# Raw Bass kernel for the two-layer adaptive FFN, GRU and routed-expert block, with hand-placed semaphores and the expert work of one chunk hidden under the GRU steps of the next

A Trainium2 kernel in raw Bass, reviewed for correctness before it was run.

## The reference

~~~python
import numpy as np
import jax
import jax.numpy as jnp
def _softmax(x, axis=-1):
    return jax.nn.softmax(x, axis=axis)
def _gelu(x):
    return jax.nn.gelu(x, approximate=True)
def _silu(x):
    return jax.nn.silu(x)
def _sigmoid(x):
    return jax.nn.sigmoid(x)
def _layernorm(x, axis=-1, eps=1e-05):
    m = jnp.mean(x, axis=axis, keepdims=True)
    v = jnp.var(x, axis=axis, keepdims=True)
    return (x - m) / jnp.sqrt(v + eps)
def _scatter_add(tgt, idx, src, axis=0):
    return tgt.at[idx].add(src)
def _segment_sum(src, seg, n):
    return jax.ops.segment_sum(src, seg, n)
kernel_name = 'mk_adaln_ffn_d2_seqx_r8_43008f'
def setup_inputs(seed: int=0):
    np.random.seed(seed)
    _w = jnp.asarray
    def _rec_inputs():
        import jax
        import jax.numpy as jnp
        _rk = jax.random.key(seed)
        x = -0.0003929 + 0.9999 * jax.random.normal(jax.random.fold_in(_rk, 1), (16, 128, 128), jnp.float32)
        _lenS = 128 - jax.random.randint(jax.random.fold_in(_rk, 7), (16,), 0, max(1, 128 // 4) + 1, jnp.int32)
        _lenS2 = 128 - jax.random.randint(jax.random.fold_in(_rk, 8), (16,), 0, max(1, 128 // 4) + 1, jnp.int32)
        fside_Bx1x1024x16_0 = 0.00222621 + 0.99962 * jax.random.normal(jax.random.fold_in(_rk, 11), (16, 1, 128, 16), jnp.float32)
        cond_1024 = -0.00745576 + 0.997402 * jax.random.normal(jax.random.fold_in(_rk, 12), (16, 128), jnp.float32)
        return (x, fside_Bx1x1024x16_0, cond_1024)
    x, fside_Bx1x1024x16_0, cond_1024 = _rec_inputs()
    def _L0_cond_setup():
        import jax, jax.numpy as jnp
        import numpy as np
        B, F_, IN, OUT, R = (32, 64, 128, 128, 16)
        key = jax.random.key(seed)
        ks = jax.random.split(key, 6)
        x = jax.random.normal(ks[0], (B, F_, IN), dtype=jnp.float32)
        u = jax.random.normal(ks[1], (B, 1, OUT, R), dtype=jnp.float32)
        v = jax.random.normal(ks[2], (B, 1, IN, R), dtype=jnp.float32)
        b = jax.random.normal(ks[3], (B, 1, OUT), dtype=jnp.float32)
        lim = 1.0 / np.sqrt(IN)
        W = jax.random.uniform(ks[4], (OUT, IN), minval=-lim, maxval=lim, dtype=jnp.float32)
        fc_bias = jax.random.uniform(ks[5], (OUT,), minval=-lim, maxval=lim, dtype=jnp.float32)
        return {'x': x, 'u': u, 'v': v, 'b': b, 'W': W, 'fc_bias': fc_bias}
    _L0_cond_all = _L0_cond_setup()
    _L0_cond_in = {k: v for k, v in _L0_cond_all.items() if k in ('W', 'fc_bias')}
    del _L0_cond_all
    def _L0_ffn_setup():
        import jax, jax.numpy as jnp
        import numpy as np
        EPS = 1e-05
        def _quantize(W):
            gamma = jnp.mean(jnp.abs(W))
            return jnp.clip(jnp.round(W / (gamma + EPS)), -1.0, 1.0)
        key = jax.random.key(seed)
        k_x, k_w1, k_b1, k_w2, k_b2 = jax.random.split(key, 5)
        n_embd = 128
        d_ff = 4 * n_embd
        B, S = (4, 512)
        bound1 = 1.0 / np.sqrt(n_embd)
        bound2 = 1.0 / np.sqrt(d_ff)
        x = jax.random.normal(k_x, (B, S, n_embd), dtype=jnp.float32)
        W1 = jax.random.uniform(k_w1, (d_ff, n_embd), jnp.float32, -bound1, bound1)
        b1 = jax.random.uniform(k_b1, (d_ff,), jnp.float32, -bound1, bound1)
        W2 = jax.random.uniform(k_w2, (n_embd, d_ff), jnp.float32, -bound2, bound2)
        b2 = jax.random.uniform(k_b2, (n_embd,), jnp.float32, -bound2, bound2)
        return {'x': x, 'W1': W1, 'b1': b1, 'W2': W2, 'b2': b2}
    _L0_ffn_all = _L0_ffn_setup()
    _L0_ffn_in = {k: v for k, v in _L0_ffn_all.items() if k in ('W1', 'b1', 'W2', 'b2')}
    del _L0_ffn_all
    def _L1_cond_setup():
        import jax, jax.numpy as jnp
        import numpy as np
        B, T, C = (64, 64, 128)
        key = jax.random.key(seed)
        ks = jax.random.split(key, 17)
        s_in = 1.0 / np.sqrt(C)
        def lin(kw, kb, fan_in):
            s = 1.0 / np.sqrt(fan_in)
            W = jax.random.uniform(kw, (C, fan_in), jnp.float32, -s, s)
            b = jax.random.uniform(kb, (C,), jnp.float32, -s, s)
            return (W, b)
        Wxz, bxz = lin(ks[0], ks[1], C)
        Whz, bhz = lin(ks[2], ks[3], C)
        Wxr, bxr = lin(ks[4], ks[5], C)
        Whr, bhr = lin(ks[6], ks[7], C)
        Wxh, bxh = lin(ks[8], ks[9], C)
        Whh, bhh = lin(ks[10], ks[11], C)
        Whq, bhq = lin(ks[12], ks[13], C)
        X = jax.random.normal(ks[14], (B, T, C), jnp.float32)
        h0 = jax.random.normal(ks[15], (B, C), jnp.float32)
        return {'X': X, 'h0': h0, 'Wxz': Wxz, 'bxz': bxz, 'Whz': Whz, 'bhz': bhz, 'Wxr': Wxr, 'bxr': bxr, 'Whr': Whr, 'bhr': bhr, 'Wxh': Wxh, 'bxh': bxh, 'Whh': Whh, 'bhh': bhh, 'Whq': Whq, 'bhq': bhq}
    _L1_cond_all = _L1_cond_setup()
    _L1_cond_in = {k: v for k, v in _L1_cond_all.items() if k in ('Wxz', 'bxz', 'Whz', 'bhz', 'Wxr', 'bxr', 'Whr', 'bhr', 'Wxh', 'bxh', 'Whh', 'bhh', 'Whq', 'bhq')}
    del _L1_cond_all
    def _L1_ffn_setup():
        import jax, jax.numpy as jnp
        import numpy as np
        B, K, D = (128, 32, 128)
        E = 32
        H = int(D * 0.25)
        def _rsqrt_uniform(key, shape, d):
            bound = d ** (-0.5)
            return jax.random.uniform(key, shape, jnp.float32, -bound, bound)
        key = jax.random.key(seed)
        ks = jax.random.split(key, 7)
        return {'x': jax.random.normal(ks[0], (B, K, D), jnp.float32), 'router_w': _rsqrt_uniform(ks[1], (E, D), D), 'router_b': _rsqrt_uniform(ks[2], (E,), D), 'weights1': _rsqrt_uniform(ks[3], (E, D, H), H), 'bias1': _rsqrt_uniform(ks[4], (E, H), H), 'weights2': _rsqrt_uniform(ks[5], (E, H, D), D), 'bias2': _rsqrt_uniform(ks[6], (E, D), D)}
    _L1_ffn_all = _L1_ffn_setup()
    _L1_ffn_in = {k: v for k, v in _L1_ffn_all.items() if k in ('router_w', 'router_b', 'weights1', 'bias1', 'weights2', 'bias2')}
    del _L1_ffn_all
    return {'x': x, 'fside_Bx1x1024x16_0': fside_Bx1x1024x16_0, 'cond_1024': cond_1024, 'L0_cond_W': _L0_cond_in['W'], 'L0_cond_fc_bias': _L0_cond_in['fc_bias'], 'L0_ffn_W1': _L0_ffn_in['W1'], 'L0_ffn_b1': _L0_ffn_in['b1'], 'L0_ffn_W2': _L0_ffn_in['W2'], 'L0_ffn_b2': _L0_ffn_in['b2'], 'L1_cond_Wxz': _L1_cond_in['Wxz'], 'L1_cond_bxz': _L1_cond_in['bxz'], 'L1_cond_Whz': _L1_cond_in['Whz'], 'L1_cond_bhz': _L1_cond_in['bhz'], 'L1_cond_Wxr': _L1_cond_in['Wxr'], 'L1_cond_bxr': _L1_cond_in['bxr'], 'L1_cond_Whr': _L1_cond_in['Whr'], 'L1_cond_bhr': _L1_cond_in['bhr'], 'L1_cond_Wxh': _L1_cond_in['Wxh'], 'L1_cond_bxh': _L1_cond_in['bxh'], 'L1_cond_Whh': _L1_cond_in['Whh'], 'L1_cond_bhh': _L1_cond_in['bhh'], 'L1_cond_Whq': _L1_cond_in['Whq'], 'L1_cond_bhq': _L1_cond_in['bhq'], 'L1_ffn_router_w': _L1_ffn_in['router_w'], 'L1_ffn_router_b': _L1_ffn_in['router_b'], 'L1_ffn_weights1': _L1_ffn_in['weights1'], 'L1_ffn_bias1': _L1_ffn_in['bias1'], 'L1_ffn_weights2': _L1_ffn_in['weights2'], 'L1_ffn_bias2': _L1_ffn_in['bias2']}
def reference(x, fside_Bx1x1024x16_0, cond_1024, L0_cond_W, L0_cond_fc_bias, L0_ffn_W1, L0_ffn_b1, L0_ffn_W2, L0_ffn_b2, L1_cond_Wxz, L1_cond_bxz, L1_cond_Whz, L1_cond_bhz, L1_cond_Wxr, L1_cond_bxr, L1_cond_Whr, L1_cond_bhr, L1_cond_Wxh, L1_cond_bxh, L1_cond_Whh, L1_cond_bhh, L1_cond_Whq, L1_cond_bhq, L1_ffn_router_w, L1_ffn_router_b, L1_ffn_weights1, L1_ffn_bias1, L1_ffn_weights2, L1_ffn_bias2):
    import jax
    import jax.numpy as jnp
    def _L0_cond_ref(x, u, v, b, W, fc_bias):
        import jax, jax.numpy as jnp
        import numpy as np
        B, F_, IN, OUT, R = (32, 64, 128, 128, 16)
        inch = x.shape[-1]
        r = v.shape[-1]
        z1 = jnp.einsum('bfi,bir->bfr', x, v[:, 0]) / inch
        z = jnp.einsum('bfr,bor->bfo', z1, u[:, 0]) / r
        y = jnp.einsum('bfi,oi->bfo', x, W) + fc_bias + z + b
        return jax.nn.gelu(y, approximate=False)
    def _L0_ffn_ref(x, W1, b1, W2, b2):
        import jax, jax.numpy as jnp
        import numpy as np
        EPS = 1e-05
        def _quantize(W):
            gamma = jnp.mean(jnp.abs(W))
            return jnp.clip(jnp.round(W / (gamma + EPS)), -1.0, 1.0)
        Wq1 = _quantize(W1)
        Wq2 = _quantize(W2)
        h = jax.nn.relu(jnp.einsum('bsd,fd->bsf', x, Wq1) + b1)
        out = jnp.einsum('bsf,df->bsd', h, Wq2) + b2
        return out
    def _L1_cond_ref(X, h0, Wxz, bxz, Whz, bhz, Wxr, bxr, Whr, bhr, Wxh, bxh, Whh, bhh, Whq, bhq):
        import jax, jax.numpy as jnp
        import numpy as np
        B, T, C = (64, 64, 128)
        Xz = jnp.einsum('btc,hc->tbh', X, Wxz) + bxz
        Xr = jnp.einsum('btc,hc->tbh', X, Wxr) + bxr
        Xh = jnp.einsum('btc,hc->tbh', X, Wxh) + bxh
        def step(H, xs):
            xz, xr, xh = xs
            Z = jax.nn.sigmoid(xz + H @ Whz.T + bhz)
            R = jax.nn.sigmoid(xr + H @ Whr.T + bhr)
            H_tilda = jnp.tanh(xh + R * H @ Whh.T + bhh)
            H_new = Z * H + (1.0 - Z) * H_tilda
            Y = H_new @ Whq.T + bhq
            return (H_new, Y)
        _, Ys = jax.lax.scan(step, h0, (Xz, Xr, Xh))
        return jnp.transpose(Ys, (1, 0, 2))
    def _L1_ffn_ref(x, router_w, router_b, weights1, bias1, weights2, bias2):
        import jax, jax.numpy as jnp
        import numpy as np
        B, K, D = (128, 32, 128)
        E = 32
        H = int(D * 0.25)
        def _rsqrt_uniform(key, shape, d):
            bound = d ** (-0.5)
            return jax.random.uniform(key, shape, jnp.float32, -bound, bound)
        b, k, d = x.shape
        x_flat = x.reshape(-1, d)
        n = x_flat.shape[0]
        logits = x_flat @ router_w.T + router_b
        routed_idx = jnp.argmax(logits, axis=-1)
        def expert_mlp(w1, b1, w2, b2):
            h = jax.nn.relu(x_flat @ w1 + b1)
            return jax.nn.relu(h @ w2 + b2)
        y_all = jax.vmap(expert_mlp)(weights1, bias1, weights2, bias2)
        out_flat = y_all[routed_idx, jnp.arange(n)]
        return out_flat.reshape(b, k, d)
    x = x + _L0_ffn_ref(_L0_cond_ref(x, fside_Bx1x1024x16_0, fside_Bx1x1024x16_0, cond_1024[:, None, :], L0_cond_W, L0_cond_fc_bias), L0_ffn_W1, L0_ffn_b1, L0_ffn_W2, L0_ffn_b2)
    x = x + _L1_ffn_ref(_L1_cond_ref(x, cond_1024, L1_cond_Wxz, L1_cond_bxz, L1_cond_Whz, L1_cond_bhz, L1_cond_Wxr, L1_cond_bxr, L1_cond_Whr, L1_cond_bhr, L1_cond_Wxh, L1_cond_bxh, L1_cond_Whh, L1_cond_bhh, L1_cond_Whq, L1_cond_bhq), L1_ffn_router_w, L1_ffn_router_b, L1_ffn_weights1, L1_ffn_bias1, L1_ffn_weights2, L1_ffn_bias2)
    return x
_drawn_inputs = setup_inputs
def setup_inputs(seed=0):
    import zlib
    import numpy as np
    out = dict(_drawn_inputs(seed))
    spreads = {}
    factors = {'fside_Bx1x1024x16_0': 2.842,
     'L0_ffn_b1': 8.0,
     'L0_ffn_b2': 8.0,
     'L1_cond_Wxz': 8.0,
     'L1_cond_bxz': 8.0,
     'L1_cond_Whz': 8.0,
     'L1_cond_bhz': 8.0,
     'L1_cond_Wxr': 8.0,
     'L1_cond_bxr': 184.841,
     'L1_cond_Whr': 24.315,
     'L1_cond_bhr': 200.0,
     'L1_cond_Wxh': 8.0,
     'L1_cond_bxh': 8.0,
     'L1_cond_Whh': 8.0,
     'L1_cond_bhh': 8.0,
     'L1_cond_Whq': 8.0,
     'L1_cond_bhq': 8.0,
     'L1_ffn_router_w': 8.0,
     'L1_ffn_router_b': 8.0,
     'L1_ffn_weights1': 8.0,
     'L1_ffn_bias1': 54.938,
     'L1_ffn_weights2': 8.0,
     'L1_ffn_bias2': 182.352}
    for name, (base, spread) in spreads.items():
        noise = np.random.default_rng([zlib.crc32(name.encode()), seed]).standard_normal(out[name].shape)
        drawn = base * np.exp(spread * noise) if base else spread * noise
        out[name] = jnp.asarray(drawn.astype(out[name].dtype))
    for name, factor in factors.items():
        out[name] = (out[name] * factor).astype(out[name].dtype)
    return out
~~~

## The kernel

A first version; none has passed the check yet.

The kernel runs the whole block on one core with everything resident in SBUF. It builds a low-rank-corrected weight per batch, applies exact GELU and a ternary FFN, scans a 128-step GRU in eight chunks of sixteen steps, and applies top-1 experts. Routing is done densely: a penalty of -1e30 silences the experts not chosen before the ReLU, and the gate biases and the second expert bias enter through three-way bf16 splits. FFN, projection and expert matmuls fill the gaps in the GRU's serial chain, all eight PSUM banks are assigned by hand, and results leave through a two-slot output buffer.

~~~python
from contextlib import ExitStack
import numpy as np
import concourse.bass as bass
from concourse import mybir
F32 = mybir.dt.float32
BF16 = mybir.dt.bfloat16
U32 = mybir.dt.uint32
ALU = mybir.AluOpType
ACT = mybir.ActivationFunctionType
AX = mybir.AxisListType
B, T, C = 16, 128, 128
R = 16
FF = 4 * C
NF = FF // C
E, HE = 32, 32
NE = E * HE // 128
STEPS = 16
K = T // STEPS
N = STEPS * B
EPS = 1e-5
LOW_RANK_SCALE = 1.0 / (C * R)
OFF = 1e30
V_FC, V_COND, V_B1, V_B2, V_BHQ, V_E1 = 0, 1, 1 + B, 1 + B + NF, 2 + B + NF, 3 + B + NF
NV = V_E1 + NE
WXR, WXZ, WXH, WHR, WHZ, WHH, WHQ = range(7)
GATES = 3
def cols(k, n=N):
    return slice(k * n, (k + 1) * n) if isinstance(k, int) else bass.ds(k * n, n)
def build(nc, xT, vT, early, vectors, ffn, gru, gate_bias, consts, expand, router,
          w1, w2, bias2, outT):
    ctx = ExitStack()
    with ctx:
        def sb(name, shape, dt=F32):
            return ctx.enter_context(nc.sbuf_tensor(name, shape, dt))
        def bank(name):
            return ctx.enter_context(nc.psum_tensor(name, [128, 512], F32))
        def sem(name):
            return ctx.enter_context(nc.semaphore(name))
        x_sb = sb("x_sb", [128, B, T])
        v_sb = sb("v_sb", [R, B, C])
        wt_sb = sb("wt_sb", [128, C])
        vec = sb("vec", [128, NV])
        ffn_sb = sb("ffn_sb", [128, 2, FF])
        gru_sb = sb("gru_sb", [128, 7, C])
        gb_sb = sb("gb_sb", [3, 2, GATES, C])
        const_sb = sb("const_sb", [128, 128 + 96 + 3])
        expand_sb = sb("expand_sb", [E, NE * 128])
        router_sb = sb("router_sb", [128, 2, E])
        w1_sb = sb("w1_sb", [128, NE * 128])
        w2_sb = sb("w2_sb", [128, NE, C])
        b2_sb = sb("b2_sb", [96, C])
        weff = sb("weff", [128, B, C])
        half_bias = sb("half_bias", [128, B])
        y_half = sb("y_half", [128, 4, T])
        erf = sb("erf", [128, 4, T])
        g = sb("g", [128, T * B])
        ones = sb("ones", [128, 128])
        ones3 = sb("ones3", [3, N], BF16)
        asum = sb("asum", [128, 2])
        gam = sb("gam", [128, 2])
        thr = sb("thr", [128, 2])
        nthr = sb("nthr", [128, 2])
        below = sb("below", [128, 2, FF])
        wq = sb("wq", [128, 2, FF])
        gsum = sb("gsum", [3, GATES * C])
        gres = sb("gres", [3, 2, GATES * C])
        gpart = sb("gpart", [3, 3, GATES * C], BF16)
        gpick = sb("gpick", [3, 2, GATES * C], BF16)
        gbias3 = sb("gbias3", [3, GATES * C], BF16)
        ident = sb("ident", [128, 128], BF16)
        expand_off = sb("expand_off", [E, NE * 128], BF16)
        b2res = sb("b2res", [96, 2, C])
        b2part = sb("b2part", [96, 3, C], BF16)
        b2pick = sb("b2pick", [96, 2, C], BF16)
        bias2_3 = sb("bias2_3", [96, C], BF16)
        x1 = sb("x1", [128, T * B])
        hid = sb("hid", [128, 4, N])
        hist = sb("hist", [128, 2, N])
        y_sb = sb("y_sb", [128, N])
        lg = sb("lg", [128, 2, E])
        top = sb("top", [128, 2, 8])
        idx = sb("idx", [128, 2, 8], U32)
        pen = sb("pen", [128, 2, 96], BF16)
        penT = sb("penT", [E, N], BF16)
        maskT = sb("maskT", [96, N], BF16)
        res = sb("res", [128, 2, N])
        r_sb = sb("r_sb", [128, 2, B])
        z_sb = sb("z_sb", [128, 2, B])
        cand = sb("cand", [128, 2, B])
        keep = sb("keep", [128, 2, B])
        rh = sb("rh", [128, 2, B])
        zh = sb("zh", [128, 2, B])
        m = sb("m", [128, 2, B])
        R_bank = [bank("R0"), bank("R1")]
        ZH_bank = [bank("ZH0"), bank("ZH1")]
        F_bank = [bank("F0"), bank("F1")]
        O_bank = bank("O")
        L_bank = bank("L")
        maskT_ps = L_bank[:, 320:320 + N // 2].bitcast(BF16)
        x_in = [sem(f"x_in{i}") for i in range(4)]
        v_in, early_in, vec_in, ffn_in, gru_in = (sem(n) for n in
            ("v_in", "early_in", "vec_in", "ffn_in", "gru_in"))
        gb_in, const_in, expand_in, router_in, w1_in, w2_in, b2_in = (sem(n) for n in
            ("gb_in", "const_in", "expand_in", "router_in", "w1_in", "w2_in", "b2_in"))
        ones_set = sem("ones_set")
        vv_mm, weff_made, y_mm, y_made, erf_made, g_made = (sem(n) for n in
            ("vv_mm", "weff_made", "y_mm", "y_made", "erf_made", "g_made"))
        hb_made, asum_made, gamma_mm, thr_step, below_made, wq_made = (sem(n) for n in
            ("hb_made", "asum_made", "gamma_mm", "thr_step", "below_made", "wq_made"))
        gb_step, b2_step, ident_made, expand_made = (sem(n) for n in
            ("gb_step", "b2_step", "ident_made", "expand_made"))
        ffn_hid_mm, ffn_relu, ffn_out_mm, x1_made = (sem(n) for n in
            ("ffn_hid_mm", "ffn_relu", "ffn_out_mm", "x1_made"))
        proj_mm = sem("proj_mm")
        whq_mm, y2_made, logit_mm, logits_made, top_made, idx_made, pen_made = (sem(n) for n in
            ("whq_mm", "y2_made", "logit_mm", "logits_made", "top_made", "idx_made", "pen_made"))
        turn_mm, masks_made, exp_hid_mm, exp_relu, exp_out_mm, res_made, out_sent = (sem(n) for n in
            ("turn_mm", "masks_made", "exp_hid_mm", "exp_relu", "exp_out_mm", "res_made", "out_sent"))
        r_mm, z_mm, cand_mm = sem("r_mm"), sem("z_mm"), sem("cand_mm")
        r_made, z_made, cand_made = sem("r_made"), sem("z_made"), sem("cand_made")
        rh_made, zh_made, keep_made, m_made, h_made = (sem(n) for n in
            ("rh_made", "zh_made", "keep_made", "m_made", "h_made"))
        block = ctx.enter_context(nc.Block())
        def hist_col(par, t):
            if t < 0:
                par, t = 1 - par, STEPS - 1
            return hist[:, par, t * B:(t + 1) * B]
        @block.sync
        def _(sp):
            sp.dma_start(v_sb[:], vT).then_inc(v_in, 16)
            for i in range(4):
                sp.dma_start(x_sb[:, 4 * i:4 * i + 4, :], xT[:, 4 * i:4 * i + 4, :]).then_inc(x_in[i], 16)
            sp.dma_start(gb_sb[:], gate_bias).then_inc(gb_in, 16)
            sp.dma_start(const_sb[:], consts).then_inc(const_in, 16)
            sp.dma_start(router_sb[:], router).then_inc(router_in, 16)
            sp.dma_start(w2_sb[:], w2).then_inc(w2_in, 16)
            sp.dma_start(b2_sb[:], bias2).then_inc(b2_in, 16)
            def store(f, par):
                sp.wait_ge(res_made, f + 1)
                sp.dma_start(outT[:, cols(f)], res[:, par, :]).then_inc(out_sent, 16)
            for f in range(K):
                store(f, f % 2)
            sp.wait_ge(out_sent, 16 * K)
        @block.gpsimd
        def _(pool):
            nc.gpsimd.memset(ones[:], 1.0).then_inc(ones_set, 1)
            nc.gpsimd.memset(ones3[:], 1.0).then_inc(ones_set, 1)
        @block.scalar
        def _(act):
            act.dma_start(wt_sb[:], early).then_inc(early_in, 16)
            act.dma_start(vec[:], vectors).then_inc(vec_in, 16)
            act.dma_start(ffn_sb[:], ffn).then_inc(ffn_in, 16)
            act.dma_start(gru_sb[:], gru).then_inc(gru_in, 16)
            act.dma_start(expand_sb[:], expand).then_inc(expand_in, 16)
            act.dma_start(w1_sb[:], w1).then_inc(w1_in, 16)
            def ffn_hidden_relu(n, j):
                act.wait_ge(ffn_hid_mm, n * NF + j + 1)
                nc.scalar.activation(hid[:, j, :], F_bank[j % 2][:, 0:N], ACT.Relu,
                                     bias=vec[:, V_B1 + j:V_B1 + j + 1]).then_inc(ffn_relu, 1)
            def y_evacuate(q):
                act.wait_ge(whq_mm, q + 1)
                nc.scalar.activation(y_sb[:], L_bank[:, 0:N], ACT.Identity,
                                     bias=vec[:, V_BHQ:V_BHQ + 1]).then_inc(y2_made, 1)
            def expert_relu(q, c):
                act.wait_ge(exp_hid_mm, q * NE + c + 1)
                nc.scalar.activation(hid[:, c % 4, :], F_bank[c % 2][:, 0:N], ACT.Relu,
                                     bias=vec[:, V_E1 + c:V_E1 + c + 1]).then_inc(exp_relu, 1)
            for i in range(4):
                act.wait_ge(y_made, i + 1)
                if i >= 1:
                    act.wait_ge(g_made, i)
                nc.scalar.activation(erf[:], y_half[:], ACT.Erf, scale=2.0 ** 0.5).then_inc(erf_made, 1)
            for j in range(NF):
                ffn_hidden_relu(0, j)
            def gru_chunk(k, par, experts, ffn):
                for t in range(STEPS):
                    p = t % 2
                    act.wait_ge(r_mm, k * STEPS + t + 1)
                    nc.scalar.activation(r_sb[:, p, :], R_bank[par][:, t * B:(t + 1) * B],
                                         ACT.Sigmoid).then_inc(r_made, 1)
                    act.wait_ge(z_mm, k * STEPS + t + 1)
                    nc.scalar.activation(z_sb[:, p, :], ZH_bank[par][:, t * B:(t + 1) * B],
                                         ACT.Sigmoid).then_inc(z_made, 1)
                    if experts and t == 1:
                        y_evacuate(k - 1)
                    act.wait_ge(cand_mm, k * STEPS + t + 1)
                    nc.scalar.activation(cand[:, p, :], ZH_bank[par][:, N + t * B:N + (t + 1) * B],
                                         ACT.Tanh).then_inc(cand_made, 1)
                    if ffn and t < NF:
                        ffn_hidden_relu(k + 1, t)
                    if experts and 7 <= t < 7 + NE:
                        expert_relu(k - 1, t - 7)
            gru_chunk(0, 0, False, True)
            for k in range(1, K - 1):
                gru_chunk(k, k % 2, True, True)
            gru_chunk(K - 1, (K - 1) % 2, True, False)
            y_evacuate(K - 1)
            for c in range(NE):
                expert_relu(K - 1, c)
        @block.vector
        def _(dve):
            def x1_evacuate(n):
                dve.wait_ge(ffn_out_mm, n + 1)
                nc.vector.scalar_tensor_tensor(
                    out=x1[:, cols(n)].rearrange("p (t b) -> p t b", b=B),
                    in0=O_bank[:, 0:N].rearrange("p (t b) -> p t b", b=B),
                    scalar=vec[:, V_B2:V_B2 + 1],
                    in1=x_sb[:, :, cols(n, STEPS)].rearrange("p b t -> p t b"),
                    op0=ALU.add, op1=ALU.add).then_inc(x1_made, 1)
            def logits(q):
                dve.wait_ge(logit_mm, q + 1)
                nc.vector.tensor_tensor(
                    lg[:], L_bank[:, N:N + 2 * E].rearrange("p (i e) -> p i e", i=2),
                    router_sb[:, 1:2, :].broadcast_to([128, 2, E]), ALU.add).then_inc(logits_made, 1)
            def best_logit(q):
                dve.wait_ge(logits_made, q + 1)
                for i in range(2):
                    nc.vector.max(top[:, i, :], lg[:, i, :]).then_inc(top_made, 1)
            def best_expert(q):
                dve.wait_ge(top_made, 2 * q + 2)
                for i in range(2):
                    nc.vector.max_index(idx[:, i, :], top[:, i, :], lg[:, i, :]).then_inc(idx_made, 1)
            def penalties(q):
                dve.wait_ge(idx_made, 2 * q + 2)
                for i in range(2):
                    nc.vector.tensor_scalar(pen[:, i, :], const_sb[:, 128:224], idx[:, i, 0:1], 1.0,
                                            ALU.is_equal, ALU.subtract).then_inc(pen_made, 1)
            def masks(q):
                dve.wait_ge(turn_mm, q + 1)
                nc.vector.tensor_copy(penT[:], maskT_ps[0:E, :]).then_inc(masks_made, 1)
                nc.vector.tensor_scalar(maskT[:], maskT_ps[0:96, :], 1.0, None, ALU.add).then_inc(masks_made, 1)
            def finish(f, par):
                dve.wait_ge(exp_out_mm, f * NE + NE)
                if not isinstance(f, int) or f >= 2:
                    dve.wait_ge(out_sent, f * 16 - 16)
                nc.vector.scalar_tensor_tensor(out=res[:, par, :], in0=O_bank[:, 0:N], scalar=0.0,
                                               in1=x1[:, cols(f)], op0=ALU.max,
                                               op1=ALU.add).then_inc(res_made, 1)
            dve.wait_ge(vec_in, 16)
            nc.vector.tensor_scalar(half_bias[:], vec[:, V_COND:V_COND + B], vec[:, V_FC:V_FC + 1], 0.5,
                                    ALU.add, ALU.mult).then_inc(hb_made, 1)
            nc.vector.tensor_copy(hist[:, 1, (STEPS - 1) * B:N], vec[:, V_COND:V_COND + B]).then_inc(h_made, 1)
            dve.wait_ge(early_in, 16)
            for i in range(4):
                dve.wait_ge(vv_mm, i + 1)
                nc.vector.scalar_tensor_tensor(
                    out=weff[:, 4 * i:4 * i + 4, :],
                    in0=[F_bank[0], F_bank[1], R_bank[0], R_bank[1]][i][:].rearrange("p (b c) -> p b c", b=4),
                    scalar=LOW_RANK_SCALE,
                    in1=wt_sb[:].rearrange("p (o c) -> p o c", o=1).broadcast_to([128, 4, C]),
                    op0=ALU.mult, op1=ALU.add).then_inc(weff_made, 1)
            dve.wait_ge(ffn_in, 16)
            nc.vector.tensor_reduce(asum[:], ffn_sb[:], AX.X, ALU.add,
                                    apply_absolute_value=True).then_inc(asum_made, 1)
            dve.wait_ge(hb_made, 1)
            for i in range(4):
                dve.wait_ge(y_mm, i + 1)
                if i >= 1:
                    dve.wait_ge(g_made, i)
                nc.vector.scalar_tensor_tensor(
                    out=y_half[:], in0=[ZH_bank[0], ZH_bank[1], O_bank, L_bank][i][:].rearrange("p (b t) -> p b t", b=4),
                    scalar=0.5,
                    in1=half_bias[:, 4 * i:4 * i + 4].rearrange("p (b o) -> p b o", o=1).broadcast_to([128, 4, T]),
                    op0=ALU.mult, op1=ALU.add).then_inc(y_made, 1)
                if i == 0:
                    dve.wait_ge(gamma_mm, 1)
                    nc.vector.tensor_scalar(gam[:], F_bank[0][:, 0:2], 1.0 / (FF * C), EPS,
                                            ALU.mult, ALU.add).then_inc(thr_step, 1)
                    dve.wait_ge(thr_step, 1)
                    nc.vector.tensor_scalar(thr[:], gam[:], 0.5, None, ALU.mult).then_inc(thr_step, 1)
                    nc.vector.tensor_scalar(nthr[:], gam[:], -0.5, None, ALU.mult).then_inc(thr_step, 1)
                    dve.wait_ge(thr_step, 3)
                dve.wait_ge(erf_made, i + 1)
                nc.vector.scalar_tensor_tensor(
                    out=g[:].rearrange("p (t b) -> p b t", b=B)[:, 4 * i:4 * i + 4, :],
                    in0=erf[:], scalar=1.0, in1=y_half[:], op0=ALU.add, op1=ALU.mult).then_inc(g_made, 1)
                if i < 2:
                    nc.vector.tensor_scalar(below[:, i, :], ffn_sb[:, i, :], nthr[:, i:i + 1], None,
                                            ALU.is_lt).then_inc(below_made, 1)
                else:
                    dve.wait_ge(below_made, i - 1)
                    nc.vector.scalar_tensor_tensor(out=wq[:, i - 2, :], in0=ffn_sb[:, i - 2, :],
                                                   scalar=thr[:, i - 2:i - 1], in1=below[:, i - 2, :],
                                                   op0=ALU.is_gt, op1=ALU.subtract).then_inc(wq_made, 1)
            dve.wait_ge(gb_in, 16)
            dve.wait_ge(const_in, 16)
            flat = gb_sb[:].rearrange("p s g c -> p s (g c)")
            nc.vector.tensor_tensor(gsum[:], flat[:, 0, :], flat[:, 1, :], ALU.add).then_inc(gb_step, 1)
            dve.wait_ge(gb_step, 1)
            nc.vector.tensor_copy(gpart[:, 0, :], gsum[:]).then_inc(gb_step, 1)
            dve.wait_ge(gb_step, 2)
            nc.vector.tensor_tensor(gres[:, 0, :], gsum[:], gpart[:, 0, :], ALU.subtract).then_inc(gb_step, 1)
            dve.wait_ge(gb_step, 3)
            nc.vector.tensor_copy(gpart[:, 1, :], gres[:, 0, :]).then_inc(gb_step, 1)
            dve.wait_ge(gb_step, 4)
            nc.vector.tensor_tensor(gres[:, 1, :], gres[:, 0, :], gpart[:, 1, :], ALU.subtract).then_inc(gb_step, 1)
            dve.wait_ge(gb_step, 5)
            nc.vector.tensor_copy(gpart[:, 2, :], gres[:, 1, :]).then_inc(gb_step, 1)
            pick = const_sb[:, 224:227]
            nc.vector.tensor_scalar(gpick[:, 0, :], gpart[:, 0, :], pick[0:3, 0:1], None, ALU.mult).then_inc(gb_step, 1)
            dve.wait_ge(gb_step, 7)
            nc.vector.scalar_tensor_tensor(out=gpick[:, 1, :], in0=gpart[:, 1, :], scalar=pick[0:3, 1:2],
                                           in1=gpick[:, 0, :], op0=ALU.mult, op1=ALU.add).then_inc(gb_step, 1)
            dve.wait_ge(gb_step, 8)
            nc.vector.scalar_tensor_tensor(out=gbias3[:], in0=gpart[:, 2, :], scalar=pick[0:3, 2:3],
                                           in1=gpick[:, 1, :], op0=ALU.mult, op1=ALU.add).then_inc(gb_step, 1)
            x1_evacuate(0)
            def router_constants(t):
                if t == 1:
                    nc.vector.tensor_copy(ident[:], const_sb[:, 0:128]).then_inc(ident_made, 1)
                if t == 2:
                    dve.wait_ge(expand_in, 16)
                    nc.vector.tensor_scalar(expand_off[:], expand_sb[:], OFF, None, ALU.mult).then_inc(expand_made, 1)
                if t == 6:
                    dve.wait_ge(b2_in, 16)
                    nc.vector.tensor_copy(b2part[:, 0, :], b2_sb[:]).then_inc(b2_step, 1)
                if t == 7:
                    dve.wait_ge(b2_step, 1)
                    nc.vector.tensor_tensor(b2res[:, 0, :], b2_sb[:], b2part[:, 0, :], ALU.subtract).then_inc(b2_step, 1)
                if t == 8:
                    dve.wait_ge(b2_step, 2)
                    nc.vector.tensor_copy(b2part[:, 1, :], b2res[:, 0, :]).then_inc(b2_step, 1)
                if t == 9:
                    dve.wait_ge(b2_step, 3)
                    nc.vector.tensor_tensor(b2res[:, 1, :], b2res[:, 0, :], b2part[:, 1, :], ALU.subtract).then_inc(b2_step, 1)
                if t == 10:
                    dve.wait_ge(b2_step, 4)
                    nc.vector.tensor_copy(b2part[:, 2, :], b2res[:, 1, :]).then_inc(b2_step, 1)
                if t == 11:
                    dve.wait_ge(b2_step, 5)
                    for i in range(3):
                        rows = slice(32 * i, 32 * i + 32)
                        nc.vector.tensor_copy(bias2_3[rows, :], b2part[rows, i, :]).then_inc(b2_step, 1)
            def gru_chunk(k, par, first, experts, ffn, fin):
                for t in range(STEPS):
                    p, q = t % 2, (t + 1) % 2
                    h_old, h_new = hist_col(par, t - 1), hist_col(par, t)
                    step = k * STEPS + t
                    dve.wait_ge(h_made, step + 1)
                    dve.wait_ge(r_made, step + 1)
                    nc.vector.tensor_tensor(rh[:, p, :], r_sb[:, p, :], h_old, ALU.mult).then_inc(rh_made, 1)
                    dve.wait_ge(z_made, step + 1)
                    nc.vector.tensor_tensor(zh[:, q, :], z_sb[:, p, :], h_old, ALU.mult).then_inc(zh_made, 1)
                    nc.vector.tensor_scalar(keep[:, p, :], z_sb[:, p, :], -1.0, 1.0,
                                            ALU.mult, ALU.add).then_inc(keep_made, 1)
                    dve.wait_ge(keep_made, step + 1)
                    dve.wait_ge(cand_made, step + 1)
                    nc.vector.tensor_tensor(m[:, q, :], keep[:, p, :], cand[:, p, :], ALU.mult).then_inc(m_made, 1)
                    dve.wait_ge(m_made, step + 1)
                    nc.vector.tensor_tensor(h_new, zh[:, q, :], m[:, q, :], ALU.add).then_inc(h_made, 1)
                    if first:
                        router_constants(t)
                    if fin and t == 0:
                        finish(k - 2, par)
                    if experts:
                        if t == 2:
                            logits(k - 1)
                        if t == 3:
                            best_logit(k - 1)
                        if t == 4:
                            best_expert(k - 1)
                        if t == 5:
                            penalties(k - 1)
                        if t == 6:
                            masks(k - 1)
                    if ffn and t == 5:
                        x1_evacuate(k + 1)
            dve.wait_ge(router_in, 16)
            gru_chunk(0, 0, True, False, True, False)
            gru_chunk(1, 1, False, True, True, False)
            for k in range(2, K - 1):
                gru_chunk(k, k % 2, False, True, True, True)
            gru_chunk(K - 1, (K - 1) % 2, False, True, False, True)
            finish(K - 2, K % 2)
            logits(K - 1)
            best_logit(K - 1)
            best_expert(K - 1)
            penalties(K - 1)
            masks(K - 1)
            finish(K - 1, (K - 1) % 2)
        @block.tensor
        def _(pe):
            mm = nc.tensor.matmul
            def ffn_hidden(n, j):
                if j >= 2:
                    pe.wait_ge(ffn_relu, n * NF + j - 1)
                mm(F_bank[j % 2][:, 0:N], wq[:, 0, j * 128:(j + 1) * 128], g[:, cols(n)],
                   start=True, stop=True).then_inc(ffn_hid_mm, 1)
            def ffn_out(n, j):
                pe.wait_ge(ffn_relu, n * NF + j + 1)
                i = mm(O_bank[:, 0:N], wq[:, 1, j * 128:(j + 1) * 128], hid[:, j, :],
                       start=(j == 0), stop=(j == NF - 1))
                if j == NF - 1:
                    i.then_inc(ffn_out_mm, 1)
            def project(n, par, gate):
                out = [R_bank[par][:, 0:N], ZH_bank[par][:, 0:N], ZH_bank[par][:, N:2 * N]][gate]
                if gate == 0:
                    pe.wait_ge(x1_made, n + 1)
                mm(out, gbias3[:, gate * C:(gate + 1) * C], ones3[:], start=(gate < 2), stop=False,
                   skip_group_check=True)
                mm(out, gru_sb[:, WXR + gate, :], x1[:, cols(n)], start=False, stop=False,
                   skip_group_check=True)
            def whq(q, par):
                mm(L_bank[:, 0:N], gru_sb[:, WHQ, :], hist[:, par, :], start=True, stop=True).then_inc(whq_mm, 1)
            def router_logits(q):
                pe.wait_ge(y2_made, q + 1)
                for i in range(2):
                    ins = mm(L_bank[:, N + i * E:N + (i + 1) * E], y_sb[:, i * 128:(i + 1) * 128],
                             router_sb[:, 0, :], start=True, stop=True)
                ins.then_inc(logit_mm, 1)
            def turn_masks(q):
                pe.wait_ge(pen_made, 2 * q + 2)
                for i in range(2):
                    ins = nc.tensor.transpose(maskT_ps[0:96, i * 128:(i + 1) * 128], pen[:, i, :], ident[:])
                ins.then_inc(turn_mm, 1)
            def expert_hidden(q, c):
                if c == 0:
                    pe.wait_ge(masks_made, 2 * q + 2)
                if c >= 2:
                    pe.wait_ge(exp_relu, q * NE + c - 1)
                mm(F_bank[c % 2][:, 0:N], expand_off[:, c * 128:(c + 1) * 128], penT[:], start=True, stop=False)
                mm(F_bank[c % 2][:, 0:N], w1_sb[:, c * 128:(c + 1) * 128], y_sb[:],
                   start=False, stop=True).then_inc(exp_hid_mm, 1)
            def expert_out(q, c):
                pe.wait_ge(exp_relu, q * NE + c + 1)
                if c == 0:
                    mm(O_bank[:, 0:N], bias2_3[:], maskT[:], start=True, stop=False)
                mm(O_bank[:, 0:N], w2_sb[:, c, :], hid[:, c % 4, :],
                   start=False, stop=(c == NE - 1)).then_inc(exp_out_mm, 1)
            pe.wait_ge(v_in, 16)
            for i in range(4):
                for b in range(4 * i, 4 * i + 4):
                    ins = mm([F_bank[0], F_bank[1], R_bank[0], R_bank[1]][i][:, (b % 4) * C:(b % 4 + 1) * C],
                             v_sb[:, b, :], v_sb[:, b, :], start=True, stop=True)
                ins.then_inc(vv_mm, 1)
            for i in range(4):
                pe.wait_ge(weff_made, i + 1)
                pe.wait_ge(x_in[i], 16)
                for b in range(4 * i, 4 * i + 4):
                    ins = mm([ZH_bank[0], ZH_bank[1], O_bank, L_bank][i][:, (b % 4) * T:(b % 4 + 1) * T],
                             weff[:, b, :], x_sb[:, b, :], start=True, stop=True)
                ins.then_inc(y_mm, 1)
                if i == 0:
                    pe.wait_ge(asum_made, 1)
                    pe.wait_ge(ones_set, 2)
                    mm(F_bank[0][:, 0:2], ones[:], asum[:], start=True, stop=True).then_inc(gamma_mm, 1)
            pe.wait_ge(g_made, 4)
            pe.wait_ge(wq_made, 2)
            pe.wait_ge(gru_in, 16)
            ffn_hidden(0, 0)
            ffn_hidden(0, 1)
            ffn_out(0, 0)
            ffn_hidden(0, 2)
            ffn_out(0, 1)
            ffn_hidden(0, 3)
            ffn_out(0, 2)
            ffn_out(0, 3)
            pe.wait_ge(gb_step, 9)
            for gate in range(GATES):
                project(0, 0, gate)
            def gru_chunk(k, par, first, experts, ffn, fin):
                for t in range(STEPS):
                    q = t % 2
                    step = k * STEPS + t
                    at = slice(t * B, (t + 1) * B)
                    h_old = hist_col(par, t - 1)
                    if first and t == 0:
                        pe.wait_ge(h_made, 1)
                        mm(R_bank[par][:, at], gru_sb[:, WHR, :], h_old, start=False, stop=True,
                           skip_group_check=True).then_inc(r_mm, 1)
                    else:
                        pe.wait_ge(zh_made, step)
                        mm(R_bank[par][:, at], gru_sb[:, WHR, :], zh[:, q, :], start=False, stop=False,
                           skip_group_check=True)
                        pe.wait_ge(m_made, step)
                        mm(R_bank[par][:, at], gru_sb[:, WHR, :], m[:, q, :], start=False, stop=True,
                           skip_group_check=True).then_inc(r_mm, 1)
                    pe.wait_ge(h_made, step + 1)
                    mm(ZH_bank[par][:, at], gru_sb[:, WHZ, :], h_old, start=False, stop=True,
                       skip_group_check=True).then_inc(z_mm, 1)
                    if ffn and t < NF:
                        ffn_hidden(k + 1, t)
                    if ffn and t == 5:
                        ffn_out(k + 1, 3)
                    if experts and t == 6:
                        turn_masks(k - 1)
                    if experts and 7 <= t < 7 + NE:
                        expert_hidden(k - 1, t - 7)
                    if ffn and t == 15:
                        project(k + 1, 1 - par, 2)
                    pe.wait_ge(z_made, step + 1)
                    pe.wait_ge(rh_made, step + 1)
                    mm(ZH_bank[par][:, N + t * B:N + (t + 1) * B], gru_sb[:, WHH, :], rh[:, q, :],
                       start=False, stop=True, skip_group_check=True).then_inc(cand_mm, 1)
                    if experts and t == 0:
                        whq(k - 1, 1 - par)
                    if experts and t == 1:
                        router_logits(k - 1)
                    if fin and t == 2:
                        pe.wait_ge(res_made, k - 1)
                    if ffn and 2 <= t < 5:
                        ffn_out(k + 1, t - 2)
                    if ffn and t == 6:
                        project(k + 1, 1 - par, 0)
                    if ffn and t == 7:
                        project(k + 1, 1 - par, 1)
                    if experts and 8 <= t < 8 + NE:
                        expert_out(k - 1, t - 8)
            gru_chunk(0, 0, True, False, True, False)
            for s, n in ((router_in, 16), (ident_made, 1), (expand_made, 1), (w1_in, 16), (w2_in, 16), (b2_step, 8)):
                pe.wait_ge(s, n)
            gru_chunk(1, 1, False, True, True, False)
            for k in range(2, K - 1):
                gru_chunk(k, k % 2, False, True, True, True)
            gru_chunk(K - 1, (K - 1) % 2, False, True, False, True)
            pe.wait_ge(h_made, K * STEPS + 1)
            whq(K - 1, (K - 1) % 2)
            router_logits(K - 1)
            turn_masks(K - 1)
            expert_hidden(K - 1, 0)
            expert_hidden(K - 1, 1)
            pe.wait_ge(res_made, K - 1)
            for c in range(NE):
                expert_out(K - 1, c)
                if c + 2 < NE:
                    expert_hidden(K - 1, c + 2)
def kernel(x, fside_Bx1x1024x16_0, cond_1024, L0_cond_W, L0_cond_fc_bias, L0_ffn_W1, L0_ffn_b1,
           L0_ffn_W2, L0_ffn_b2, L1_cond_Wxz, L1_cond_bxz, L1_cond_Whz, L1_cond_bhz, L1_cond_Wxr,
           L1_cond_bxr, L1_cond_Whr, L1_cond_bhr, L1_cond_Wxh, L1_cond_bxh, L1_cond_Whh, L1_cond_bhh,
           L1_cond_Whq, L1_cond_bhq, L1_ffn_router_w, L1_ffn_router_b, L1_ffn_weights1,
           L1_ffn_bias1, L1_ffn_weights2, L1_ffn_bias2):
    import concourse.bacc as bacc
    from concourse.bass_utils import run_bass_kernel_spmd
    a = np.asarray
    f32 = np.float32
    rows = [a(L0_cond_fc_bias)[None], a(cond_1024), a(L0_ffn_b1).reshape(NF, 128), a(L0_ffn_b2)[None],
            a(L1_cond_bhq)[None], a(L1_ffn_bias1).reshape(NE, 128)]
    arrays = {
        "xT": a(x).transpose(2, 0, 1),
        "vT": a(fside_Bx1x1024x16_0)[:, 0].transpose(2, 0, 1),
        "early": a(L0_cond_W).T,
        "vectors": np.concatenate(rows, 0).T,
        "ffn": np.stack([a(L0_ffn_W1).T, a(L0_ffn_W2).T.reshape(NF, 128, C).transpose(1, 0, 2).reshape(128, FF)], 1),
        "gru": np.stack([a(w).T for w in (L1_cond_Wxr, L1_cond_Wxz, L1_cond_Wxh, L1_cond_Whr,
                                          L1_cond_Whz, L1_cond_Whh, L1_cond_Whq)], 1),
        "gate_bias": np.stack([np.stack([np.stack([a(L1_cond_bxr), a(L1_cond_bxz), a(L1_cond_bxh)]),
                                         np.stack([a(L1_cond_bhr), a(L1_cond_bhz), a(L1_cond_bhh)])])] * 3),
        "consts": np.concatenate([np.eye(128, dtype=f32), np.tile(np.arange(E, dtype=f32), (128, 3)),
                                  np.eye(128, 3, dtype=f32)], 1),
        "expand": np.repeat(np.eye(E, dtype=f32), HE, axis=1),
        "router": np.stack([a(L1_ffn_router_w).T, np.stack([a(L1_ffn_router_b)] * 128)], 1),
        "w1": a(L1_ffn_weights1).transpose(1, 0, 2).reshape(C, E * HE),
        "w2": a(L1_ffn_weights2).reshape(NE, 128, C).transpose(1, 0, 2),
        "bias2": np.concatenate([a(L1_ffn_bias2)] * 3, 0),
    }
    arrays = {n: np.ascontiguousarray(v) for n, v in arrays.items()}
    nc = bacc.Bacc("TRN2", target_bir_lowering=False, num_devices=1)
    args = [nc.dram_tensor(n, v.shape, mybir.dt.from_np(v.dtype), kind="ExternalInput").ap()
            for n, v in arrays.items()]
    out = nc.dram_tensor("outT", (C, T * B), F32, kind="ExternalOutput").ap()
    build(nc, *args, out)
    r = run_bass_kernel_spmd(nc, [arrays], core_ids=[0])
    return np.ascontiguousarray(a(r.results[0]["outT"]).reshape(C, T, B).transpose(2, 1, 0))
~~~

## The check

The check is the build for the chip, then a run in the instruction-level simulator with its race detector on. The run must end, and the outputs must be finite and agree with the reference within bounds. The ways it can end:

A. it passes
B. a data race: two accesses to the same memory (SBUF, PSUM or DRAM) that nothing orders, a PSUM bank conflict among them
C. a semaphore race: a wait that different increments can meet, or an increment or clear that is not ordered with a wait and can change what the wait sees
D. deadlock or hang: instructions wait on each other for ever, whether the build finds the cycle, the simulator stops, or the run times out
E. NaN or inf turns up in an output or on the way
F. wrong values: finite, but they differ from the reference by more than the check allows
G. a read of memory that was never written or still holds another tile's data, or an access out of bounds
H. the build refuses the kernel: no space, an operand or instruction that the hardware rules do not allow, or a check of the builder such as low-precision accumulation
I. the chip stops the program with an error

## The review, before the run

**Output buffer `res` (least trusted).** `finish(f)` writes `res[:, f%2, :]`, and SP stores it with `.then_inc(out_sent, 16)`. All eight stores share `out_sent`.

Before slot reuse DVE runs `dve.wait_ge(out_sent, f * 16 - 16)`. For f=2 that is 16, meant as "store 0 has finished". SP waits only on `res_made` between stores. `finish(1)` precedes `finish(2)` on DVE by a whole chunk, so store 1 may already be in flight. Up to 32 increments are then possible against a wait for 16, and no program edge says which DMA supplies them.

The Trainium skill's DMA page says completion is not FIFO per issuing engine, and that two in-flight DMAs sharing a semaphore can satisfy an intermediate wait early. The same shape recurs at f=3..7 (32 to 96). The final `16 * K` is a full count and is sound. The inputs avoid the problem: `x_in` has one semaphore per transfer. Timing will almost certainly hide this, but a detector reasoning about order need not accept it.

**GRU chain, safe.**
- The R matmul at step s waits `zh_made`, which follows `r_made`, so ACT has left the R bank.
- The candidate matmul waits `z_made` and `rh_made`. The next z matmul waits `h_made`, which follows `cand_made`, so the ZH bank is ordered.
- `h_made` starts at 1 from the initial copy, so `step + 1` is right.
- Slot parities of `zh` and `m` match: DVE writes `(t+1)%2` and PE reads `t%2` one step later, across chunk edges too.

**PSUM written bits, safe.** Gate 1 starts the ZH bank at t=7. Gate 2 follows at t=15 with `start=False` onto cleared bits and overwrites. No other start hits that bank in between.

**O bank, safe.**
- `ffn_out` at t=2 waits `res_made >= k-1`.
- `expert_out` at t=8 follows `project`, which waited `x1_made`.
- The tail waits `res_made, K - 1`.

**F banks and `hid`, safe.**
- `ffn_out(.,3)` at t=5 waits for the last ReLU before experts start at t=7.
- `expert_out(.,7)` at t=15 waits for ReLU 8 before the next chunk.
- Each `hid` slot's earlier PE read precedes the matmul whose increment releases ACT's rewrite.

**L bank, safe.** Columns 0:256, 256:320 and 320:448 are disjoint. Engines alternate through `whq_mm`, `y2_made`, `logit_mm`, `pen_made`, `turn_mm` and `masks_made`.

**Same-engine reads on DVE, safe.** `thr_step` 1 and 3, `gb_step` to 9, `b2_step` to 8, `keep_made` and `m_made` are all waited. `finish` reads `x1` ordered through PE's `x1_made` wait and `exp_out_mm`.

**Loads, safe.** ACT never waits `vec_in`, but DVE does before `y_made`. DVE never waits `x_in`, but PE does before `y_mm`.

**Deadlock.** Each wait is met by work earlier in the step order: `x1_evacuate(k+1)` at t=5 needs the `ffn_out(.,3)` that PE issues before that step's candidate matmul; `masks` at t=6 needs `turn_masks`, issued early in t=6. No cycle found.

**Layout and arithmetic.** Vector columns total 31. Weight transposes, expert column order `e*32+h`, the threefold mask rows, the strict ternary threshold and `erf(y_half*sqrt(2))` all agree with the reference. The penalty stays finite and ReLU removes it. An argmax flip from rounding is possible but unlikely.

**Space and build.** SBUF use is roughly 110 KiB per partition, PSUM is exactly eight banks, and about 63 semaphores are used. The U32 pointer scalar in `penalties` is allowed by the skill's VectorE page. Positional arguments of `tensor_reduce` are a small residual risk.

A 0.31, B 0.08, C 0.47, D 0.02, E 0.01, F 0.04, G 0.01, H 0.05, I 0.01

Forecast: C

## The result

The version failed with a semaphore race.

~~~text
SemaphoreRace: DVE (I-1935) waits for semaphore $151 out_sent >= 16, which can be met by SP (I-63) (incremented it to 16) and also by SP (I-65) (incremented it to 32): on hardware the wait may pass after either.
~~~

## The repair

A later version passed the same check. Against the failing version:

~~~diff
--- before.py
+++ after.py
@@ -50,9 +50,8 @@
         w2_sb = sb("w2_sb", [128, NE, C])
         b2_sb = sb("b2_sb", [96, C])
         weff = sb("weff", [128, B, C])
-        half_bias = sb("half_bias", [128, B])
-        y_half = sb("y_half", [128, 4, T])
-        erf = sb("erf", [128, 4, T])
+        seq_bias = sb("seq_bias", [128, B])
+        pre = sb("pre", [128, 2, 4, T])
         g = sb("g", [128, T * B])
         ones = sb("ones", [128, 128])
         ones3 = sb("ones3", [3, N], BF16)
@@ -103,10 +102,10 @@
         gb_in, const_in, expand_in, router_in, w1_in, w2_in, b2_in = (sem(n) for n in
             ("gb_in", "const_in", "expand_in", "router_in", "w1_in", "w2_in", "b2_in"))
         ones_set = sem("ones_set")
-        vv_mm, weff_made, y_mm, y_made, erf_made, g_made = (sem(n) for n in
-            ("vv_mm", "weff_made", "y_mm", "y_made", "erf_made", "g_made"))
-        hb_made, asum_made, gamma_mm, thr_step, below_made, wq_made = (sem(n) for n in
-            ("hb_made", "asum_made", "gamma_mm", "thr_step", "below_made", "wq_made"))
+        vv_mm, weff_made, pre_mm, pre_made, g_made = (sem(n) for n in
+            ("vv_mm", "weff_made", "pre_mm", "pre_made", "g_made"))
+        bias_made, asum_made, gamma_mm, thr_step, below_made, wq_made = (sem(n) for n in
+            ("bias_made", "asum_made", "gamma_mm", "thr_step", "below_made", "wq_made"))
         gb_step, b2_step, ident_made, expand_made = (sem(n) for n in
             ("gb_step", "b2_step", "ident_made", "expand_made"))
         ffn_hid_mm, ffn_relu, ffn_out_mm, x1_made = (sem(n) for n in
@@ -138,9 +137,9 @@
             def store(f, par):
                 sp.wait_ge(res_made, f + 1)
                 sp.dma_start(outT[:, cols(f)], res[:, par, :]).then_inc(out_sent, 16)
+                sp.wait_ge(out_sent, 16 * f + 16)
             for f in range(K):
                 store(f, f % 2)
-            sp.wait_ge(out_sent, 16 * K)
         @block.gpsimd
         def _(pool):
             nc.gpsimd.memset(ones[:], 1.0).then_inc(ones_set, 1)
@@ -166,10 +165,9 @@
                 nc.scalar.activation(hid[:, c % 4, :], F_bank[c % 2][:, 0:N], ACT.Relu,
                                      bias=vec[:, V_E1 + c:V_E1 + c + 1]).then_inc(exp_relu, 1)
             for i in range(4):
-                act.wait_ge(y_made, i + 1)
-                if i >= 1:
-                    act.wait_ge(g_made, i)
-                nc.scalar.activation(erf[:], y_half[:], ACT.Erf, scale=2.0 ** 0.5).then_inc(erf_made, 1)
+                act.wait_ge(pre_made, i + 1)
+                nc.scalar.activation(g[:].rearrange("p (t b) -> p b t", b=B)[:, 4 * i:4 * i + 4, :],
+                                     pre[:, i % 2, :, :], ACT.Gelu).then_inc(g_made, 1)
             for j in range(NF):
                 ffn_hidden_relu(0, j)
             def gru_chunk(k, par, experts, ffn):
@@ -237,8 +235,8 @@
                                                in1=x1[:, cols(f)], op0=ALU.max,
                                                op1=ALU.add).then_inc(res_made, 1)
             dve.wait_ge(vec_in, 16)
-            nc.vector.tensor_scalar(half_bias[:], vec[:, V_COND:V_COND + B], vec[:, V_FC:V_FC + 1], 0.5,
-                                    ALU.add, ALU.mult).then_inc(hb_made, 1)
+            nc.vector.tensor_scalar(seq_bias[:], vec[:, V_COND:V_COND + B], vec[:, V_FC:V_FC + 1], None,
+                                    ALU.add).then_inc(bias_made, 1)
             nc.vector.tensor_copy(hist[:, 1, (STEPS - 1) * B:N], vec[:, V_COND:V_COND + B]).then_inc(h_made, 1)
             dve.wait_ge(early_in, 16)
             for i in range(4):
@@ -252,16 +250,16 @@
             dve.wait_ge(ffn_in, 16)
             nc.vector.tensor_reduce(asum[:], ffn_sb[:], AX.X, ALU.add,
                                     apply_absolute_value=True).then_inc(asum_made, 1)
-            dve.wait_ge(hb_made, 1)
+            dve.wait_ge(bias_made, 1)
             for i in range(4):
-                dve.wait_ge(y_mm, i + 1)
-                if i >= 1:
-                    dve.wait_ge(g_made, i)
-                nc.vector.scalar_tensor_tensor(
-                    out=y_half[:], in0=[ZH_bank[0], ZH_bank[1], O_bank, L_bank][i][:].rearrange("p (b t) -> p b t", b=4),
-                    scalar=0.5,
-                    in1=half_bias[:, 4 * i:4 * i + 4].rearrange("p (b o) -> p b o", o=1).broadcast_to([128, 4, T]),
-                    op0=ALU.mult, op1=ALU.add).then_inc(y_made, 1)
+                dve.wait_ge(pre_mm, i + 1)
+                if i >= 2:
+                    dve.wait_ge(g_made, i - 1)
+                nc.vector.tensor_tensor(
+                    pre[:, i % 2, :, :],
+                    [ZH_bank[0], ZH_bank[1], O_bank, L_bank][i][:].rearrange("p (b t) -> p b t", b=4),
+                    seq_bias[:, 4 * i:4 * i + 4].rearrange("p (b o) -> p b o", o=1).broadcast_to([128, 4, T]),
+                    ALU.add).then_inc(pre_made, 1)
                 if i == 0:
                     dve.wait_ge(gamma_mm, 1)
                     nc.vector.tensor_scalar(gam[:], F_bank[0][:, 0:2], 1.0 / (FF * C), EPS,
@@ -270,10 +268,6 @@
                     nc.vector.tensor_scalar(thr[:], gam[:], 0.5, None, ALU.mult).then_inc(thr_step, 1)
                     nc.vector.tensor_scalar(nthr[:], gam[:], -0.5, None, ALU.mult).then_inc(thr_step, 1)
                     dve.wait_ge(thr_step, 3)
-                dve.wait_ge(erf_made, i + 1)
-                nc.vector.scalar_tensor_tensor(
-                    out=g[:].rearrange("p (t b) -> p b t", b=B)[:, 4 * i:4 * i + 4, :],
-                    in0=erf[:], scalar=1.0, in1=y_half[:], op0=ALU.add, op1=ALU.mult).then_inc(g_made, 1)
                 if i < 2:
                     nc.vector.tensor_scalar(below[:, i, :], ffn_sb[:, i, :], nthr[:, i:i + 1], None,
                                             ALU.is_lt).then_inc(below_made, 1)
@@ -439,7 +433,7 @@
                 for b in range(4 * i, 4 * i + 4):
                     ins = mm([ZH_bank[0], ZH_bank[1], O_bank, L_bank][i][:, (b % 4) * T:(b % 4 + 1) * T],
                              weff[:, b, :], x_sb[:, b, :], start=True, stop=True)
-                ins.then_inc(y_mm, 1)
+                ins.then_inc(pre_mm, 1)
                 if i == 0:
                     pe.wait_ge(asum_made, 1)
                     pe.wait_ge(ones_set, 2)
~~~

## Why

**The lines.** SP sends every result chunk on one semaphore and never waits on that semaphore between sends:

`sp.wait_ge(res_made, f + 1)`
`sp.dma_start(outT[:, cols(f)], res[:, par, :]).then_inc(out_sent, 16)`

The only wait SP makes on `out_sent` comes after all eight stores: `sp.wait_ge(out_sent, 16 * K)`. DVE waits on the same semaphore in `finish` before it reuses a slot: `dve.wait_ge(out_sent, f * 16 - 16)`.

**Which trip.** The thresholds are 16, 32, … 96 for f = 2 … 7, all different. The reported `out_sent >= 16` is therefore `finish(2)`, which DVE runs in chunk 4 at t = 0 through `finish(k - 2, par)`. It is about to overwrite `res[:, 0, :]`, which store 0 reads.

**The order of events.**
1. In chunk 2, `finish(0)` raises `res_made` to 1 and SP issues store 0.
2. In chunk 3, `finish(1)` raises `res_made` to 2. SP's wait for store 1 is now met, and nothing makes SP first see store 0 finished. Store 1 is issued.
3. In chunk 4, DVE waits for 16. Both stores may be in flight or done by then.

The message says this. SP (I-63) took the semaphore to 16 and SP (I-65) took it to 32; a store emits one wait and one DMA, which fits two numbers apart and stores 0 and 1. The threshold was chosen as if stores complete in issue order. No edge says so, so the count does not identify store 0. The waits for f = 3 to 7 have the same form; the message names only the first.

**What removes it.** The repair adds one line at the end of `store`:

`sp.wait_ge(out_sent, 16 * f + 16)`

SP cannot issue store f + 1 until store f has delivered its full count. Only one store is ever in flight, so a value of 16 or more proves store 0 complete, and `f * 16 - 16` proves stores 0 to f - 2 complete. This is a cure: it adds the missing order rather than hiding the wait. The deleted `sp.wait_ge(out_sent, 16 * K)` is replaced by the last trip, where 16 * 7 + 16 is 128. The added wait cannot deadlock, because it waits only for DMAs that SP has already issued. After its loads SP has only the later stores left to hold up.

**What has nothing to do with it.** The rest of the diff replaces the erf-based GELU with one `ACT.Gelu` activation, replaces `y_half` by a double-buffered `pre` and `half_bias` by the unhalved `seq_bias`, adjusts the `g_made` waits to match, and renames `y_mm`, `y_made` and `hb_made`. None of it touches `out_sent`, `res` or `finish`.

**Not settled.** No run shows the added wait alone. The erf version with only that line should pass this point (not run). Whether it would then meet some other failure is not shown, because the message names one fault only. A semaphore for each `res` slot would not by itself need SP to serialise stores to different slots (not run).

## On a chip

It could do harm: by the Trainium skill's DMA page the 16 increments of a copy come from up to 16 engines that finish independently, so 15 from store 0 and 1 from store 1 would pass the wait and `finish(2)` could overwrite bytes of `res[:, 0, :]` not yet read, putting chunk 2's values into chunk 0's output columns. That page records stale data on trn2 from two DMAs sharing a semaphore in one test program. In this kernel two chunks of GRU steps lie between `finish(0)` and `finish(2)`, so a wrong result at that wait would need a very late engine; no chip run is shown.

## The review in hindsight

The review forecast C and named the semaphore, the waiter and the two stores that the message later reported. The deciding step was to ask which increments could fill the count: "Up to 32 increments are then possible against a wait for 16, and no program edge says which DMA supplies them." It reached this by noticing that "SP waits only on `res_made` between stores" and that `finish(1)` comes before `finish(2)` on DVE, so store 1 is free to be in flight. It also separated the sound full-count wait at the end, and the per-transfer `x_in` semaphores, from the unsound intermediate counts.

One point was weaker. "Timing will almost certainly hide this" was given without a figure, and the review still put 0.31 on a pass, although the same sentence adds that "a detector reasoning about order need not accept it". The check judges order, not elapsed time: the message speaks of what the wait "can be met by", so the distance of a chunk between the two stores gave no protection.

## What to carry to other kernels

When several DMAs increment one semaphore, list for every intermediate wait all the DMAs that can already have been issued; if their increments together can reach the threshold in more than one way, the wait does not name the transfer it was written for. Issue order on one queue does not close this, and neither does a long gap in time. Two ways to add the missing order are to wait for each transfer's full count before issuing the next, as the passing version does, or to give each in-flight buffer its own semaphore; after either, check again which transfers can feed each wait. A wait for the total of every increment the semaphore ever receives does not have this ambiguity, even where the intermediate waits do.
